# A change to a kernel

A Trainium2 kernel in Tile. Each change is traced through the code before it is run; then its result is given, and at the end why.

## The inputs

From the reference program:

~~~python
kernel_name = 'mk_gps_d2_gnn_r16_e8e491'
~~~

The reference program's inputs, by name, type and shape:

~~~text
x: float32 [625, 512]
src: int32 [10000]
dst: int32 [10000]
edge_type_2: int32 [10000]
L0_gnn_basis1: float32 [30, 512, 512]
L0_gnn_att1: float32 [2, 30]
L0_gnn_gate_w1: float32 [2, 512, 1]
L0_gnn_root1: float32 [512, 512]
L0_gnn_bias1: float32 [512]
L0_gnn_basis2: float32 [30, 512, 512]
L0_gnn_att2: float32 [2, 30]
L0_gnn_gate_w2: float32 [2, 512, 1]
L0_gnn_root2: float32 [512, 512]
L0_gnn_bias2: float32 [512]
L0_mix_kqv_w: float32 [512, 1536]
L0_mix_kqv_b: float32 [1536]
L0_mix_proj_w: float32 [512, 512]
L0_mix_proj_b: float32 [512]
L0_mix_n1_g: float32 [512]
L0_mix_n1_b: float32 [512]
L0_mix_n2_g: float32 [512]
L0_mix_n2_b: float32 [512]
L0_mix_mlp_w1: float32 [512, 512]
L0_mix_mlp_b1: float32 [512]
L0_mix_mlp_w2: float32 [512, 512]
L0_mix_mlp_b2: float32 [512]
L0_mix_w: float32 [256, 512]
L0_ffn_router_w: float32 [64, 512]
L0_ffn_w1: float32 [128, 512]
L0_ffn_b1: float32 [128]
L0_ffn_w2: float32 [512, 128]
L0_ffn_b2: float32 [512]
L1_gnn_norm1_g: float32 [512]
L1_gnn_norm1_b: float32 [512]
L1_gnn_norm2_g: float32 [512]
L1_gnn_norm2_b: float32 [512]
L1_gnn_W_conv: float32 [512, 512]
L1_gnn_b_conv: float32 [512]
L1_gnn_Wq: float32 [512, 512]
L1_gnn_Wk: float32 [512, 512]
L1_gnn_Wv: float32 [512, 512]
L1_gnn_Wo: float32 [512, 512]
L1_gnn_proj: float32 [256, 64]
L1_mix_w_qkv: float32 [1536, 512]
L1_mix_w_proj: float32 [512, 512]
L1_mix_b_proj: float32 [512]
L1_ffn_Wg: float32 [512, 8]
L1_ffn_bg: float32 [8]
L1_ffn_W1: float32 [8, 512, 2048]
L1_ffn_b1: float32 [8, 2048]
L1_ffn_W2: float32 [8, 2048, 512]
L1_ffn_b2: float32 [8, 512]
~~~

## The kernel

This version passes the check below. Parts that the changes do not touch are left out, as marked.

~~~python
from contextlib import ExitStack
import numpy as np
import concourse.bass as bass
import concourse.tile as tile
from concourse import mybir
from concourse.bass import ds
from concourse._compat import with_exitstack
F32 = mybir.dt.float32
F32R = mybir.dt.float32r
F16 = mybir.dt.float16
BF16 = mybir.dt.bfloat16
I32 = mybir.dt.int32
U32 = mybir.dt.uint32
AF = mybir.ActivationFunctionType
OP = mybir.AluOpType
AX = mybir.AxisListType
PSUM = bass.MemoryType.PSUM
N, D = 625, 512
TP, NT = 125, 5
FC, FW = 4, 628
HALF = 314
E = 10000
EP, ET = 125, 80
NB, NR = 30, 2
# ... lines 25 to 32 stand in the diff
    V, S, G, T, Q = nc.vector, nc.scalar, nc.gpsimd, nc.tensor, nc.sync
    def dump(name, ap):
        if dbg is not None:
            dbg(tc, name, ap)
    cp = ctx.enter_context(tc.tile_pool(name="cp", bufs=1))
    big = ctx.enter_context(tc.tile_pool(name="big", bufs=1))
    sm = ctx.enter_context(tc.tile_pool(name="sm", bufs=2))
# ... lines 40 to 59 stand in the diff
    tri = cp.tile([128, 128], BF16, name="tri")
# ... lines 61 to 68 stand in the diff
        Q.dma_start(t, I[name])
        return t
    def rowbias(name, tag="rb", src=None, bufs=1):
        a = I[name] if src is None else src
# ... lines 73 to 96 stand in the diff
        V.tensor_scalar_add(ve, var, eps)
        V.tensor_single_scalar(t.bitcast(I32), ve.bitcast(I32), 1, op=OP.arith_shift_right)
        V.tensor_scalar(y.bitcast(I32), t.bitcast(I32), -1.0, float(0x5F3759DF), op0=OP.mult, op1=OP.add)
        V.tensor_scalar_mul(vh, ve, -0.5)
        for _ in range(3):
            V.tensor_tensor(t, y, y, op=OP.mult)
            V.tensor_tensor(t, t, vh, op=OP.mult)
            V.scalar_tensor_tensor(y, t, 1.5, y, op0=OP.add, op1=OP.mult)
        return y
    def layernorm(src, eps, dst):
        mv = sm.tile([TP, NT, 2], F32, name="ln_mv", tag="ln_mv")
        for t in range(NT):
            st = sm.tile([TP, 6], F32, name="ln_st", tag="ln_st")
            V.bn_stats(st, src[:, t])
            V.bn_aggr(mv[:, t], st)
        rs = rsqrt(mv[:, :, 1], eps, TP, NT)
        for t in range(NT):
            V.tensor_scalar(dst[:, t], src[:, t], mv[:, t, 0:1], rs[:, t : t + 1],
                            op0=OP.subtract, op1=OP.mult)
    def pad(t):
        V.memset(f32(t)[:, :, N:FW], 0.0)
# ... lines 118 to 127 stand in the diff
            pad(hi)
            pad(lo)
        if full is not None:
            pad(full)
        for t in range(NT):
            ps = ps1("tp").rearrange("p (c n) -> p c n", c=FC)
# ... lines 134 to 142 left out
    def mm_fm(ps, pairs, m, first=True, last=True):
# ... lines 144 to 153 left out
    def mm_tm(ps, pairs, t, ncols=512):
        n = len(pairs)
        for i, ((xh, xl), (wh, wl)) in enumerate(pairs):
            for c in range(FC):
                sl = slice(TP * t, TP * t + TP)
                seq = [(xh, wh), (xh, wl), (xl, wh)]
                for j, (x, w) in enumerate(seq):
# ... lines 161 to 163 left out
        return ps[:, :, :HALF]
    def h2(ap):
        return ap.rearrange("p (h n) -> p h n", h=2)
# ... lines 167 to 179 stand in the diff
    kqvb = colbias("L0_mix_kqv_b_c", 8)
    mb1 = colbias("L0_mix_mlp_b1")
    fb1 = colbias("L0_ffn_b1", 1)
# ... lines 183 to 187 left out
    for ly in (1, 2):
        a = I[f"L0_gnn_att{ly}"]
        t = cp.tile([128, NR, NB], F32, name=f"att{ly}")
        Q.dma_start(t, bass.AP(tensor=a.tensor, offset=a.offset, ap=[[0, 128], [NB, NR], [1, NB]]))
        b = cp.tile([120, 144], F32, name=f"attbd{ly}")
        V.memset(b, 0.0)
        for r in range(NR):
            for ic in range(4):
                k = 16 + r * 64 + ic * 16
                Q.dma_start(b[ic * NB : ic * NB + NB, k : k + 1], a[r].rearrange("(b o) -> b o", o=1))
        att[ly] = (t, b)
    xn_t = ftile("xn")
# ... lines 200 to 206 stand in the diff
        def carve(p, shape, dt, at=None):
            n = -(-int(np.prod(shape)) * (4 if dt in (F32, I32) else 2) // 4)
            o = off[0] if at is None else at
            if at is None:
                off[0] += n
            t = base[:p, o : o + n]
            t = t if dt == F32 else t.bitcast(dt)
# ... lines 214 to 220 stand in the diff
        G.iota(io10, pattern=[[1, NKEY]], base=0, channel_multiplier=0,
               allow_small_or_imprecise_dtypes=True)
        ioS = carve(128, [NS], F32)
        G.iota(ioS, pattern=[[1, NS]], base=0, channel_multiplier=0,
               allow_small_or_imprecise_dtypes=True)
        io128 = carve(128, [128], F16)
        G.iota(io128, pattern=[[1, 128]], base=0, channel_multiplier=0,
               allow_small_or_imprecise_dtypes=True)
        it = carve(EP, [ET], F32)
        V.tensor_scalar(it, srcf, float(TP), None, op0=OP.is_ge)
# ... lines 231 to 238 left out
        V.scalar_tensor_tensor(key, tyf, float(NT), it, op0=OP.mult, op1=OP.add)
        oh = carve(EP, [ET, NKEY], BF16)
        V.tensor_tensor(oh, key.rearrange("p (t o) -> p t o", o=1).broadcast_to([EP, ET, NKEY]),
                        io10[:EP].rearrange("p (o k) -> p o k", o=1).broadcast_to([EP, ET, NKEY]),
                        op=OP.is_equal)
        pt = ps1("ab_tot")
        for k in range(NKEY):
# ... lines 246 to 251 stand in the diff
                        op=OP.mult)
        rk = ps2("ab_rank")
        hw = ET * NKEY // 2
        ohf = oh.rearrange("p t k -> p (t k)")
        pvf = pv.rearrange("p t k -> p (t k)")
        for h in range(2):
            T.matmul(rk[:EP, h, :hw], tri[:EP, :EP], ohf[:, hw * h : hw * h + hw], start=True, stop=False)
            T.matmul(rk[:EP, h, :hw], onesb[:ET, :EP], pvf[:, hw * h : hw * h + hw], start=False, stop=True)
        prod = carve(EP, [ET, NKEY], F32, at=0)
# ... lines 261 to 267 stand in the diff
        cm = carve(128, [1], F32)
# ... lines 269 to 282 stand in the diff
               allow_small_or_imprecise_dtypes=True)
        pk = carve(EP, [2 * ET], F16)
        pkv = pk.rearrange("p (t a) -> p t a", a=2)
# ... lines 286 to 297 left out
        for k in range(NKEY):
# ... lines 299 to 311 left out
            dst = AT[r][:TP, :, TP * i : TP * i + TP]
# ... lines 313 to 321 left out
    def dense_adjacency():
        iof = sm.tile([128, N], F32, name="iof", tag="T", bufs=3)
        G.iota(iof, pattern=[[1, N]], base=0, channel_multiplier=0, allow_small_or_imprecise_dtypes=True)
# ... lines 325 to 327 left out
        def count(part, row, col, r, dst):
# ... lines 329 to 331 left out
            with tc.For_i(0, ET) as t:
                ei = sm.tile([EP, 3], I32, name="dn_i", tag="rb", bufs=1)
# ... lines 334 to 349 left out
            Q.dma_start(dst, o)
        for part in range(NT):
            for r in range(NR):
                count(part, "dst", "src", r, ATf[r][part])
            count(part, "src", "dst", None, ASf[part])
# ... lines 355 to 362 stand in the diff
        for c in range(FC):
            ps = ps2("tp2")
            for t in range(NT):
                b, q = divmod(t, 4)
                T.transpose(ps[:, b, TP * q : TP * q + TP], tm(lnx)[:, t, 128 * c : 128 * c + 128], ident[:TP, :TP])
            full = sm.tile([128, N], F32, name="hfull", tag="T", bufs=3)
            for b, (lo, hi) in enumerate(((0, 500), (500, 625))):
# ... lines 370 to 384 stand in the diff
            W = load_w(I["L0_mix_kqv_w"][:, 512 * off : 512 * off + 512], "kqv%d" % off)
            xh, xl = fm(ftile(which + "T_hi", F32R)), fm(ftile(which + "T_lo", F32R))
            pxd = ps1(which + "_xd")
            for m in range(FC):
                ps = ps2(which + "T")
                mm_fm(ps, [(W, hT)], m)
                b = kqvb[:, 4 * off + m : 4 * off + m + 1]
                S.activation(h2(xh[:, m]), v2(ps), AF.Identity, bias=b)
                V.scalar_tensor_tensor(h2(xl[:, m]), v2(ps), b, h2(f32(xh[:, m])), op0=OP.add, op1=OP.subtract)
                sq = sm.tile([128, FW], F32, name="sq", tag="T", bufs=3)
                S.activation(h2(sq), v2(ps), AF.Square, bias=b)
                for t in range(NT):
                    T.matmul(pxd[:TP, 2 * t : 2 * t + 2], sq[:, TP * t : TP * t + TP], half_c,
                             start=m == 0 and t == 0, stop=m == FC - 1, skip_group_check=True)
# ... lines 399 to 405 stand in the diff
        kph, kpl = kp_t[:, 0], kp_t[:, 1]
        for t, ps, nx in feature_side("k", 0):
# ... lines 408 to 414 stand in the diff
            e = sm.tile([TP, 256], F32, name="kpe", tag="U", bufs=2)
            S.activation(e, ps[:TP, :256], AF.Exp, bias=nx)
            pt = ps1("qpT").rearrange("p (m n) -> p m n", m=4)
            for m in range(2):
                T.transpose(pt[:, m, :TP], e[:, 128 * m : 128 * m + 128], ident[:TP, :TP])
            sl = slice(TP * t, TP * t + TP)
            S.copy(qph[:, :, sl], pt[:, :2, :TP])
            V.tensor_tensor(qpl[:, :, sl], pt[:, :2, :TP], f32(qph[:, :, sl]), op=OP.subtract)
        VW = 514
        vh = ftile("v_hi", F32R)[:TP, : NT * VW].rearrange("p (t d) -> p t d", t=NT)
        vl = ftile("v_lo", F32R)[:TP, : NT * VW].rearrange("p (t d) -> p t d", t=NT)
        V.memset(f32(vh[:, :, 0:2]), 1.0)
        V.memset(f32(vl[:, :, 0:2]), 0.0)
# ... lines 428 to 434 stand in the diff
            S.copy(vh[:, t, 2:], vf)
            G.tensor_tensor(vl[:, t, 2:], vf, f32(vh[:, t, 2:]), op=OP.subtract)
        kv_t = ftile("kv", F32R)[:, : 4 * VW].rearrange("p (a m n) -> p a m n", a=2, m=2)
# ... lines 438 to 452 left out
        for t in range(NT):
# ... lines 454 to 461 left out
            V.tensor_scalar(den, ps[:TP, 0, 0:1], 1.0 / 256, 1e-8, op0=OP.mult, op1=OP.add)
            V.reciprocal(den, den)
            V.tensor_scalar(y[:, t, :256], ps[:TP, 0, 2:258], 1.0 / 256, den, op0=OP.mult, op1=OP.mult)
            V.tensor_scalar(y[:, t, 256:], ps[:TP, 1, :256], 1.0 / 256, den, op0=OP.mult, op1=OP.mult)
        yT = to_fm(y, "yT")
        W = load_w(I["L0_mix_proj_w"], "proj")
# ... lines 468 to 474 stand in the diff
            G.tensor_tensor(y2[:, t], y2[:, t], f32(vl[:, t, 2:]), op=OP.add)
        lny = ftile("lny")
        layernorm(y2, eps3, tm(lny))
        yT = (fm(ftile("h2T_hi", F32R)), fm(ftile("h2T_lo", F32R)))
        pad(yT[0])
        pad(yT[1])
        for c in range(FC):
            ps = ps2("tp2")
            for t in range(NT):
                b, q = divmod(t, 4)
                T.transpose(ps[:, b, TP * q : TP * q + TP], tm(lny)[:, t, 128 * c : 128 * c + 128], ident[:TP, :TP])
            full = sm.tile([128, N], F32, name="hfull", tag="T", bufs=3)
            for b, (lo, hi) in enumerate(((0, 500), (500, 625))):
# ... lines 488 to 494 stand in the diff
            ps = ps2("mlp1")
            mm_fm(ps, [(W, yT)], m)
# ... lines 497 to 507 stand in the diff
            Q.dma_start(xr, I["x"][TP * t : TP * t + TP])
# ... lines 509 to 543 stand in the diff
        gs = sm.tile([2, FW], F32, name=name + "_s", tag="T", bufs=3)
        S.activation(h2(gs), ps[:2, :, :HALF], AF.Sigmoid)
        pt = ps1(name + "_t")
        for t in range(NT):
            T.transpose(pt[:TP, 2 * t : 2 * t + 2], gs[:, TP * t : TP * t + TP], ident[:2, :2])
        g = sm.tile([TP, NT, NR], F32, name=name, tag="gate")
# ... lines 550 to 552 left out
    for ly in (1, 2):
        raw = sm.tile([128, FC, NR], F32, name="gwraw", tag="gwraw")
# ... lines 555 to 559 left out
    def gate_stationary(ly):
        wt = wtile("gate", F32R)
# ... lines 562 to 579 left out
    def aggregate(ysrc, g, r, ly):
# ... lines 581 to 587 left out
        for m in range(FC):
            ps = ps2("z")
            ms = slice(128 * m, 128 * m + 128)
            for t in range(NT):
                for j, y in enumerate((yh, yl)):
                    for h in range(2):
                        T.matmul(ps[:, h, :HALF], y[:, t, ms], AT[r][:TP, t, HALF * h : HALF * h + HALF],
                                 start=t == 0 and j == 0, stop=t == NT - 1 and j == 1)
# ... lines 596 to 621 stand in the diff
        V.tensor_tensor(hT[1][:, m], h1T[:, m], f32(hT[0][:, m]), op=OP.subtract)
    h1 = tm(ftile("h1"))
    for t in range(NT):
        ps = ps1("h1t")
        for c in range(FC):
            T.transpose(ps[:TP, 128 * c : 128 * c + 128], h1T[:, c, TP * t : TP * t + TP], ident)
        S.copy(h1[:, t], ps[:TP])
    dump("h1", h1)
    g = gates(gate_stationary(2), hT, "gate2")
# ... lines 631 to 646 stand in the diff
    dump("x1", x1)
    def ffn0(x1):
# ... lines 649 to 661 stand in the diff
        ps = ps2("rt")
        mm_fm(ps, [((hv[0][:, 0], hv[1][:, 0]), xT)], 0)
        lg = sm.tile([64, FW], F32, name="lg", tag="T", bufs=3)
        S.copy(h2(lg), ps[:64, :, :HALF])
        ps = ps2("f0")
        mm_fm(ps, [((hv[0][:, 1], hv[1][:, 1]), xT)], 0)
        full = sm.tile([128, FW], F32, name="f0full", tag="T", bufs=3)
        S.activation(h2(full), v2(ps), AF.Gelu, bias=fb1)
# ... lines 670 to 677 left out
        pr, oh, mk, pm, io64, _ = r3
        ptv = pt[:TP, :320].rearrange("p (t e) -> p t e", t=NT)
        mx = sm.tile([TP, NT], F32, name="mx", tag="mx")
        V.tensor_reduce(mx, ptv, axis=AX.X, op=OP.max)
        V.tensor_tensor(pr, ptv, mx.rearrange("p (t o) -> p t o", o=1).broadcast_to([TP, NT, 64]), op=OP.subtract)
        S.activation(pr, pr, AF.Exp)
        V.tensor_reduce(mx, pr, axis=AX.X, op=OP.add)
# ... lines 685 to 693 left out
        G.iota(io64, pattern=[[0, NT], [1, 64]], base=0, channel_multiplier=0, allow_small_or_imprecise_dtypes=True)
        V.tensor_tensor(oh, io64, ixf[:, :, 0:1].broadcast_to([TP, NT, 64]), op=OP.is_equal)
        V.tensor_tensor(mk, io64, ixf[:, :, 1:2].broadcast_to([TP, NT, 64]), op=OP.is_equal)
        V.tensor_tensor(mk, mk, oh, op=OP.add)
        mb = sm.tile([TP, NT, 64], BF16, name="mb", tag="T", bufs=3)
        V.tensor_copy(mb, mk)
        V.tensor_tensor(pm, pr, mk, op=OP.mult)
# ... lines 701 to 709 left out
        V.tensor_reduce(gk, pm, axis=AX.X, op=OP.add)
        b2 = rowbias("L0_ffn_b2")
        x2 = tm(ftile("x2"))
        for t in range(NT):
            ps = ps1("f0o")
            sl = slice(TP * t, TP * t + TP)
            for j, (a, b) in enumerate(((0, hi), (0, lo), (1, hi))):
                T.matmul(ps[:TP], ft[:, a, sl], b[:, 1024:1536], start=j == 0, stop=j == 2)
            V.tensor_tensor(x2[:, t], ps[:TP], b2, op=OP.add)
            V.scalar_tensor_tensor(x2[:, t], x2[:, t], gk[:, t : t + 1], x1[:, t], op0=OP.mult, op1=OP.add)
# ... lines 720 to 727 stand in the diff
        mv = ex.tile([128, FC, 2], F32, name=name + "_mv", tag="bn_mv", bufs=2)
        for c in range(FC):
            st = ex.tile([128, 2, 6], F32, name="bn_st", tag="bn_st", bufs=2)
            V.bn_stats(st[:, 0], src[:, c, :512])
            V.bn_stats(st[:, 1], src[:, c, 512:N])
            V.bn_aggr(mv[:, c], st)
        y = rsqrt(mv[:, :, 1], eps5, 128, FC)
# ... lines 735 to 754 stand in the diff
        for t in range(NT):
# ... lines 756 to 762 stand in the diff
        xbT = fm(ftile("xbT"))
        for c in range(FC):
            V.tensor_scalar(xbT[:, c, :N], full[:, c, :N], mv[:, c, 0:1], sc[:, c : c + 1], op0=OP.subtract, op1=OP.mult)
            S.activation(xbT[:, c, :N], xbT[:, c, :N], AF.Identity, bias=b1n[:, c : c + 1])
        xbh, xbl = tm(ftile("xb_hi", F32R)), tm(ftile("xb_lo", F32R))
# ... lines 768 to 787 left out
        with tc.If(crowded()):
            onesf = sm.tile([128, 128], F32, name="onesf", tag="U", bufs=2)
            V.memset(onesf, 1.0)
            for m in range(-1, FC):
# ... lines 792 to 803 left out
                else:
                    fl = sm.tile([128, FW], F32, name="agf", tag="T", bufs=3)
                    V.tensor_tensor(h2(fl), v2(ps), h2(rdeg), op=OP.mult)
                    S.copy(ah[:, m], fl)
                    G.tensor_tensor(al[:, m], fl, f32(ah[:, m]), op=OP.subtract)
        pre = fm(ftile("pre"))
        for m in range(FC):
            ps = ps2("conv")
# ... lines 812 to 818 stand in the diff
        pj = sm.tile([128, 256], F32, name="projT", tag="U", bufs=2)
        for k in range(2):
            Q.dma_start(pj[64 * k : 64 * k + 64], I["L1_gnn_proj"])
        hb = ex.tile([128, 2], F32, name="hb", tag="hb", bufs=1)
# ... lines 823 to 832 stand in the diff
            for m in range(FC):
                for c in range(FC):
                    T.matmul(ps[:, m], W[:, c, 128 * m : 128 * m + 128], full[:, c, :128], start=c == 0, stop=c == FC - 1)
            tq, sq = sa[:, 2 * k], sa[:, 2 * k + 1]
            S.activation(tq, ps, AF.Copy, scale=sc4)
            S.activation(sq, tq, AF.Square)
            pd = ps1("diag")
            for c in range(FC):
# ... lines 841 to 847 stand in the diff
                puv = pu.rearrange("p b (h m) -> p (b h) m", m=256)
                for hh in range(4):
                    h = 4 * hg + hh
                    po = 64 * (h % 2)
                    T.matmul(puv[:, 2 * (hh % 2) + hh // 2], tq[po : po + 64, h // 2], pj[po : po + 64], start=True, stop=True)
                mx = ex.tile([128, 4], F32, name="umax", tag="umax", bufs=2)
# ... lines 854 to 872 left out
                ev = eu[:, 4 * hg : 4 * hg + 4]
                V.tensor_scalar(ev, ev, 1.0 / 16, 1e-6, op0=OP.mult, op1=OP.add)
        W = raw_w("L1_gnn_Wv")
        ps = ps1("av")
        for c in range(FC):
            T.matmul(ps, full[:, c, :128], W[:, c], start=c == 0, stop=c == FC - 1)
# ... lines 879 to 885 stand in the diff
                T.matmul(ps[:, h // 4, 65 * (h % 4) : 65 * (h % 4) + 65],
# ... lines 887 to 893 stand in the diff
                h, mc = divmod(4 * b + k, 2)
                T.transpose(pt[:, k], expu["Wq"][:, h, 128 * mc : 128 * mc + 128], ident)
            (V.tensor_copy if b % 2 else S.copy)(qT[:, 4 * b : 4 * b + 4], pt)
        ps = ps2("attn")
# ... lines 898 to 901 left out
        at = sm.tile([128, 8, 64], F32, name="attn", tag="T", bufs=3)
# ... lines 903 to 914 left out
        W = raw_w("L1_gnn_Wo")
        ps = ps1("wo").rearrange("p (c n) -> p c n", c=FC)
# ... lines 917 to 936 left out
        W = load_w(wqkv[:, 512:1024], "mk")
# ... lines 938 to 942 left out
        W = load_w(wqkv[:, 1024:], "mv")
# ... lines 944 to 948 left out
        W = load_w(wqkv[:, :512], "mq")
# ... lines 950 to 954 left out
        ps = ps1("mkv").rearrange("p (c n) -> p c n", c=FC)
# ... lines 956 to 959 left out
        bd = sm.tile([128, FC, 128], F32, name="bd", tag="U", bufs=2)
# ... lines 961 to 971 left out
        W = load_w(I["L1_mix_w_proj"], "mproj")
        bb = ex.tile([128, FC], F32, name="bb", tag="bb", bufs=2)
        V.tensor_tensor(bb, bproj, b2n, op=OP.add)
        for m in range(FC):
            ps = ps2("mproj")
            mm_fm(ps, [(W, (oh_, ol_))], m)
            for h in range(2):
                o = pre[:, m, HALF * h : min(HALF * h + HALF, N)]
                V.scalar_tensor_tensor(o, ps[:, h, : o.shape[-1]], bb[:, m : m + 1], o, op0=OP.add, op1=OP.add)
        x3 = tm(ftile("x3"))
        for t in range(NT):
            ps = ps1("x3t")
            for c in range(FC):
# ... lines 985 to 991 stand in the diff
    xT = to_fm(tm(lx), "x4T")
    raw = ex.tile([128, FC, 8], F32, name="wg", tag="wg", bufs=1)
    Q.dma_start(raw, I["Wg"])
    bgc = ex.tile([8, 1], F32, name="bg", tag="bg", bufs=1)
    Q.dma_start(bgc, I["bg"])
    wt = wtile("wgp", F32R)
# ... lines 998 to 1001 left out
    ps = ps2("rt1")
# ... lines 1003 to 1017 left out
    G.iota(io8, pattern=[[0, NT], [1, 8]], base=0, channel_multiplier=0, allow_small_or_imprecise_dtypes=True)
# ... lines 1019 to 1028 left out
    V.tensor_tensor(mb, oh1, oh2, op=OP.add)
    V.tensor_tensor(oh2, oh2, w12[:, 1].broadcast_to([TP, NT, 8]), op=OP.mult)
    V.tensor_tensor(cmb, cmb, oh2, op=OP.add)
# ... lines 1032 to 1038 left out
    ei = ex.tile([TP, 8], U32, name="ei", tag="eidx", bufs=1)
# ... lines 1040 to 1044 left out
    cs = ex.tile([TP, 8, NT], F32, name="cs", tag="cs", bufs=1)
    for p in range(8):
        V.tensor_scalar(oh1, io8, ef[:, p : p + 1], None, op0=OP.is_equal)
        V.tensor_tensor(oh1, oh1, cmb, op=OP.mult)
# ... lines 1049 to 1054 left out
    L.close()
    dump("cs", cs)
    dump("eidx", eidx)
    dump("na", na[:, 0:1])
    with tc.tile_pool(name="fy", bufs=1, space=PSUM) as fy:
# ... lines 1060 to 1066 stand in the diff
                hi, lo = wtile("fhi", F32R), wtile("flo", F32R)
                S.copy(hi, raw.rearrange("p k w o -> p (k w o)"))
                G.tensor_tensor(lo, raw.rearrange("p k w o -> p (k w o)"), f32(hi), op=OP.subtract)
                return [w.rearrange("p (k w o) -> p k w o", k=2, w=2) for w in (hi, lo)]
# ... lines 1071 to 1076 left out
                    ht = big.tile([128, 2576], F32R, tag="F", name="hT", bufs=NF)[:, : 2 * FW]
# ... lines 1078 to 1122 left out
def layout(inputs):
# ... lines 1124 to 1134 left out
              "L1_gnn_b_conv", "L1_mix_b_proj"):
        o[k] = col(a[k])
    o["L0_mix_kqv_b_c"] = col(a["L0_mix_kqv_b"][:1024])
# ... lines 1138 to 1150 stand in the diff
    o["bg"] = a["L1_ffn_bg"].reshape(8, 1).copy()
    o["W1"] = np.ascontiguousarray(a["L1_ffn_W1"].reshape(8, 4, 128, 16, 128).transpose(0, 3, 2, 1, 4))
    o["W2"] = a["L1_ffn_W2"].reshape(8, 16, 128, 512)
    o["b1"] = np.ascontiguousarray(a["L1_ffn_b1"].reshape(8, 16, 128).transpose(0, 2, 1))
    return o
def kernel(**inputs):
# ... lines 1157 to 1160 left out
    I = {k[3:]: nc.dram_tensor(k, v.shape, mybir.dt.from_np(v.dtype), kind="ExternalInput").ap()
# ... lines 1162 to 1167 left out
~~~

## The check

Each version is built for the chip and then run in the instruction-level simulator with its race detector on. The run must end, and the outputs must be finite and agree with the reference within bounds. A version can fail by a data race, a semaphore race, a deadlock, NaN or inf, wrong values, a read of memory that it has not written, or a refusal by the build. The simulator fills memory that was never written with NaN and refuses most reads of bytes that still belong to an earlier tile. Tile gives a tile its slot at its first write; tiles of one tag take their slots in the order in which the code first writes them, while other ready work may be reordered; a deadlock over slots is found when the kernel is built. The race detector takes semaphore waits and drains, with what follows from them, as order. Queue order serves between TensorE's matmuls and transposes, except in the row-tile case below; on another engine it does not order a compute instruction's write after an earlier compute instruction's read, whatever the distance. It also counts as data races, when nothing orders them, two engines on one PSUM bank and 32-partition quadrant, reads included; two matmuls from different row tiles of one tiling mode into one bank and quadrant; and two Pool instructions in which different Q7 cores both read or both write the same 16 partitions, the cores being counted from each operand's start partition. A wait on an engine's compute instruction covers its earlier compute instructions. Most reads of SBUF or PSUM bytes last written under another tensor's name are refused, padding included.

## Change 1, to the kernel above

~~~diff
--- before.py
+++ after.py
@@ -25,8 +25,7 @@
 CAPT = 9
 NKEY = 2 * NT
 NS = NKEY * CAPT
-OD1, OD2 = 320, 352
-BLK = 8
+SPLIT = {1: (512, 512, 0, 0), 2: (512, 512, 512, 0)}
 @with_exitstack
 def gps_kernel(ctx: ExitStack, tc: tile.TileContext, I: dict, out: bass.AP, dbg=None):
     nc = tc.nc
@@ -40,20 +39,22 @@
     dram = ctx.enter_context(tc.tile_pool(name="dram", bufs=1, space=bass.MemoryType.DRAM))
     top = ExitStack()
     bp_ = []
-    NF, NW, NBAS = 8, 6, 5
+    NF, NW, NBAS = 8, 4, 5
     def ftile(name, dt=F32):
         return big.tile([128, 2576], dt, tag="F", name=name, bufs=NF)
     def fm(t):
         return t[:, : FC * FW].rearrange("p (c n) -> p c n", c=FC)
     def tm(t):
         return t[:TP, : NT * D].rearrange("p (t d) -> p t d", t=NT)
-    def wtile(name, dt=F32):
-        return big.tile([128, 2048], dt, tag="W", name=name, bufs=NW)
+    def wtile(name, dt=F32, tag="W"):
+        return big.tile([128, 2048], dt, tag=tag, name=name, bufs=NW)
+    def btile(name, n):
+        return bp_[0].tile([128, 1024], F32, tag="B", name=name, bufs=NBAS)[:, :n]
     def w4(t):
         return t.rearrange("p (c o) -> p c o", c=FC)
     def f32(ap):
         return ap.bitcast(F32)
-    jp = cp.tile([128, 128], I32, name="jp")
+    jp = sm.tile([128, 128], I32, name="jp", tag="U", bufs=2)
     G.iota(jp, pattern=[[1, 128]], base=0, channel_multiplier=-1)
     ident = cp.tile([128, 128], F32, name="ident")
     V.tensor_scalar(ident, jp, 0.0, None, op0=OP.is_equal)
@@ -61,8 +62,6 @@
     V.tensor_scalar(tri, jp, 0.0, None, op0=OP.is_gt)
     onesb = cp.tile([128, 128], BF16, name="onesb")
     V.memset(onesb, 1.0)
-    ones_r = cp.tile([128, 128], F32R, name="ones_r")
-    V.memset(f32(ones_r), 1.0)
     eps5, eps3 = 1e-5, 1e-3
     def colbias(name, n=FC):
         t = cp.tile([128, n], F32, name="c_" + name)
@@ -73,24 +72,17 @@
         t = sm.tile([128, D], F32, name="r_" + name, tag=tag, bufs=bufs)
         Q.dma_start(t[:TP], bass.AP(tensor=a.tensor, offset=a.offset, ap=[[0, TP], [1, D]]))
         return t[:TP]
-    def split_w(raw, name, lo_eng=None):
-        hi = wtile(name + "_hi", F32R)
-        lo = wtile(name + "_lo", F32R)
-        S.copy(hi, raw)
-        (lo_eng or G).tensor_tensor(lo, raw, f32(hi), op=OP.subtract)
-        return w4(hi), w4(lo)
-    def load_w(src, name, scale=None, lo_eng=None):
-        raw = wtile(name + "_raw")
-        Q.dma_start(w4(raw), src.rearrange("(c p) o -> p c o", p=128))
-        if scale is None:
-            return split_w(raw, name, lo_eng)
-        hi = wtile(name + "_hi", F32R)
-        lo = wtile(name + "_lo", F32R)
-        for c in range(FC):
-            S.activation(w4(hi)[:, c], w4(raw)[:, c], AF.Copy, scale=scale[:, c : c + 1])
-            V.scalar_tensor_tensor(w4(lo)[:, c], w4(raw)[:, c], scale[:, c : c + 1],
-                                   f32(w4(hi)[:, c]), op0=OP.mult, op1=OP.subtract)
-        return w4(hi), w4(lo)
+    def load_w(src, name, tag="W", cols=512, w=None):
+        if w is None:
+            w = w4(wtile(name + "_hi", F32R, tag)), w4(wtile(name + "_lo", F32R, tag))
+        hi, lo = w
+        for c2 in range(2):
+            raw = btile(name + "_raw", 2 * cols).rearrange("p (c o) -> p c o", c=2)
+            Q.dma_start(raw, src[256 * c2 : 256 * c2 + 256].rearrange("(c p) o -> p c o", p=128))
+            cs = slice(2 * c2, 2 * c2 + 2)
+            S.copy(hi[:, cs], raw)
+            G.tensor_tensor(lo[:, cs], raw, f32(hi[:, cs]), op=OP.subtract)
+        return hi, lo
     def rsqrt(var, eps, p, n):
         r = sm.tile([p, 4, n], F32, name="rsq", tag="rsq")
         ve, vh, y, t = (r[:, k] for k in range(4))
@@ -118,10 +110,13 @@
     L = ExitStack()
     bp_.append(top.enter_context(tc.tile_pool(name="bas", bufs=1)))
     pp = L.enter_context(tc.tile_pool(name="pp", bufs=1, space=PSUM))
+    NPB = 2
     def ps2(name):
         return pp.tile([128, 2, 512], F32, tag="mm", name=name, bufs=2)
     def ps1(name):
-        return pp.tile([128, 512], F32, tag="b", name=name, bufs=3)
+        return pp.tile([128, 512], F32, tag="b", name=name, bufs=NPB)
+    def psr(name):
+        return ps2(name)[:, 0]
     def to_fm(src, name, full=None, split=True):
         if split:
             hi, lo = fm(ftile(name + "_hi", F32R)), fm(ftile(name + "_lo", F32R))
@@ -167,13 +162,6 @@
     x_sb = ftile("x_sb")
     for t in range(NT):
         G.dma_start(tm(x_sb)[:, t], I["x"][TP * t : TP * t + TP])
-    edges = {}
-    for nm in ("src", "dst", "edge_type_2"):
-        ti = sm.tile([EP, ET], I32, name="ei_" + nm, tag="ei", bufs=1)
-        Q.dma_start(ti, I[nm].rearrange("(p t) -> p t", p=EP))
-        tf = cp.tile([EP, ET], F32, name="ef_" + nm)
-        V.tensor_copy(tf, ti)
-        edges[nm] = tf
     bias1 = colbias("L0_gnn_bias1")
     n1g, n1b = colbias("L0_mix_n1_g"), colbias("L0_mix_n1_b")
     n2g, n2b = colbias("L0_mix_n2_g"), colbias("L0_mix_n2_b")
@@ -200,7 +188,7 @@
     xn = tm(xn_t)
     layernorm(tm(x_sb), eps5, xn)
     dump("xn", xn)
-    AT = [cp.tile([128, NT, FW], F32R, name=f"AT{r}") for r in range(NR)]
+    AT = [p.tile([128, NT, FW], F32R, name=f"AT{r}") for r, p in enumerate((bp_[0], cp))]
     def build_adjacency():
         base = ftile("adj")
         off = [ET * NKEY]
@@ -214,7 +202,11 @@
             if len(shape) == 2:
                 t = t.rearrange("p (a b) -> p a b", b=shape[1])
             return t
-        srcf, dstf, tyf = edges["src"], edges["dst"], edges["edge_type_2"]
+        srcf, dstf, tyf = (carve(EP, [ET], F32) for _ in range(3))
+        for k, (tf, nm) in enumerate(((srcf, "src"), (dstf, "dst"), (tyf, "edge_type_2"))):
+            ti = carve(EP, [ET], I32, at=k * ET)
+            Q.dma_start(ti, I[nm].rearrange("(p t) -> p t", p=EP))
+            V.tensor_copy(tf, ti)
         for r in range(NR):
             V.memset(f32(AT[r])[:, :, N:FW], 0.0)
         io10 = carve(128, [NKEY], F32)
@@ -246,6 +238,7 @@
             T.matmul(pt[:ET, k : k + 1], oh[:, :, k], onesb[:EP, 0:1], start=True, stop=True)
         totb = carve(ET, [NKEY], BF16)
         V.tensor_copy(totb, pt[:ET, :NKEY])
+        pv_at = off[0]
         pv = carve(ET, [ET, NKEY], BF16)
         V.tensor_tensor(pv, tri[:ET, :ET].rearrange("p (t o) -> p t o", o=1).broadcast_to([ET, ET, NKEY]),
                         totb.rearrange("p (o k) -> p o k", o=1).broadcast_to([ET, ET, NKEY]),
@@ -261,7 +254,7 @@
         pf = prod.rearrange("p t k -> p (t k)")
         V.tensor_tensor(pf.rearrange("p (h n) -> p h n", h=2), rk[:EP, :, :hw],
                         ohf.rearrange("p (h n) -> p h n", h=2), op=OP.mult)
-        pos = carve(EP, [ET], F32)
+        pos = carve(EP, [ET], F32, at=pv_at + 0 * ET)
         V.tensor_reduce(pos, prod, axis=AX.X, op=OP.add)
         pc = ps1("ab_cnt")
         T.matmul(pc[:, :NKEY], onesb[:ET, :], totb, start=True, stop=True)
@@ -269,14 +262,14 @@
         V.tensor_reduce(cm, pc[:, :NKEY], axis=AX.X, op=OP.max)
         flag = cp.tile([128, 1], I32, name="flag")
         V.tensor_copy(flag, cm)
-        posi = carve(EP, [ET], I32)
+        posi = carve(EP, [ET], I32, at=pv_at + 1 * ET)
         V.tensor_copy(posi, pos)
         V.tensor_single_scalar(posi, posi, 7, op=OP.arith_shift_right)
-        hi = carve(EP, [ET], F32)
+        hi = carve(EP, [ET], F32, at=pv_at + 2 * ET)
         V.tensor_copy(hi, posi)
-        slo = carve(EP, [ET], F32)
+        slo = carve(EP, [ET], F32, at=pv_at + 3 * ET)
         V.scalar_tensor_tensor(slo, hi, -128.0, pos, op0=OP.mult, op1=OP.add)
-        shi = carve(EP, [ET], F32)
+        shi = carve(EP, [ET], F32, at=pv_at + 4 * ET)
         V.scalar_tensor_tensor(shi, key, float(CAPT), hi, op0=OP.mult, op1=OP.add)
         ioN = carve(128, [N + 1], F16, at=2 * NS)[:, :N]
         G.iota(ioN, pattern=[[1, N]], base=1, channel_multiplier=0,
@@ -355,8 +348,10 @@
     dump("AT0", f32(AT[0][:TP]))
     dump("AT1", f32(AT[1][:TP]))
     def mix0():
+        xn2 = tm(ftile("xn2"))
+        Q.dma_start(xn2, xn_d)
         lnx = ftile("lnx")
-        layernorm(xn, eps3, tm(lnx))
+        layernorm(xn2, eps3, tm(lnx))
         hT = (fm(ftile("hT_hi", F32R)), fm(ftile("hT_lo", F32R)))
         pad(hT[0])
         pad(hT[1])
@@ -370,15 +365,10 @@
                 S.activation(full[:, lo:hi], ps[:, b, : hi - lo], AF.Identity,
                              bias=n1b[:, c : c + 1], scale=n1g[:, c : c + 1])
             S.copy(hT[0][:, c, :N], full)
-            V.tensor_tensor(hT[1][:, c, :N], full, f32(hT[0][:, c, :N]), op=OP.subtract)
+            G.tensor_tensor(hT[1][:, c, :N], full, f32(hT[0][:, c, :N]), op=OP.subtract)
         wT = {}
-        wraw = wtile("mixw_raw")
-        ww = w4(wraw)[:, :, :256]
-        Q.dma_start(ww, I["L0_mix_w"].rearrange("(c p) o -> p c o", p=128))
         wt = wtile("mixw", F32R).rearrange("p (a c o) -> p a c o", a=2, c=FC)
-        S.copy(wt[:, 0], ww)
-        G.tensor_tensor(wt[:, 1], ww, f32(wt[:, 0]), op=OP.subtract)
-        wT = (wt[:, 0], wt[:, 1])
+        wT = load_w(I["L0_mix_w"], "mixw", cols=256, w=(wt[:, 0], wt[:, 1]))
         half_c = cp.tile([128, 2], F32, name="half_c")
         V.memset(half_c, -0.5)
         def feature_side(which, off):
@@ -399,7 +389,7 @@
             nxd = sm.tile([TP, 2 * NT], F32, name="nxd", tag="nxd")
             V.tensor_copy(nxd, pxd[:TP, : 2 * NT])
             for t in range(NT):
-                ps = ps1(which + "_w")
+                ps = psr(which + "_w")
                 mm_tm(ps[:TP, :256], [((xh, xl), wT)], t, 256)
                 yield t, ps, nxd[:, 2 * t : 2 * t + 1]
         kp_t = ftile("kp", F32R)[:TP, :2560].rearrange("p (a t m) -> p a t m", a=2, m=256)
@@ -408,7 +398,7 @@
             e = sm.tile([TP, 256], F32, name="kpe", tag="U", bufs=2)
             S.activation(e, ps[:TP, :256], AF.Exp, bias=nx)
             S.copy(kph[:, t], e)
-            V.tensor_tensor(kpl[:, t], e, f32(kph[:, t]), op=OP.subtract)
+            G.tensor_tensor(kpl[:, t], e, f32(kph[:, t]), op=OP.subtract)
         qp_t = ftile("qp", F32R)[:, : 4 * FW].rearrange("p (a m n) -> p a m n", a=2, m=2)
         qph, qpl = qp_t[:, 0], qp_t[:, 1]
         for t, ps, nx in feature_side("q", 1):
@@ -428,7 +418,7 @@
         W = load_w(I["L0_mix_kqv_w"][:, 1024:1536], "kqv2")
         vb = rowbias("L0_mix_kqv_b_v")
         for t in range(NT):
-            ps = ps1("v")
+            ps = psr("v")
             mm_tm(ps[:TP], [(hT, W)], t)
             vf = sm.tile([TP, D], F32, name="vf", tag="U", bufs=2)
             V.tensor_tensor(vf, ps[:TP], vb, op=OP.add)
@@ -468,7 +458,7 @@
         pb = rowbias("L0_mix_proj_b")
         y2 = tm(ftile("y2"))
         for t in range(NT):
-            ps = ps1("proj")
+            ps = psr("proj")
             mm_tm(ps[:TP], [(yT, W)], t)
             V.tensor_tensor(y2[:, t], ps[:TP], pb, op=OP.add)
             G.tensor_tensor(y2[:, t], y2[:, t], f32(vh[:, t, 2:]), op=OP.add)
@@ -488,7 +478,7 @@
                 S.activation(full[:, lo:hi], ps[:, b, : hi - lo], AF.Identity,
                              bias=n2b[:, c : c + 1], scale=n2g[:, c : c + 1])
             S.copy(yT[0][:, c, :N], full)
-            V.tensor_tensor(yT[1][:, c, :N], full, f32(yT[0][:, c, :N]), op=OP.subtract)
+            G.tensor_tensor(yT[1][:, c, :N], full, f32(yT[0][:, c, :N]), op=OP.subtract)
         W = load_w(I["L0_mix_mlp_w1"], "mlp1")
         gT = (fm(ftile("gT_hi", F32R)), fm(ftile("gT_lo", F32R)))
         for m in range(FC):
@@ -497,11 +487,11 @@
             full = sm.tile([128, FW], F32, name="gfull", tag="T", bufs=3)
             S.activation(h2(full), v2(ps), AF.Gelu, bias=mb1[:, m : m + 1])
             S.copy(gT[0][:, m], full)
-            V.tensor_tensor(gT[1][:, m], full, f32(gT[0][:, m]), op=OP.subtract)
+            G.tensor_tensor(gT[1][:, m], full, f32(gT[0][:, m]), op=OP.subtract)
         W = load_w(I["L0_mix_mlp_w2"], "mlp2")
         b2 = rowbias("L0_mix_mlp_b2")
         for t in range(NT):
-            ps = ps1("mlp2")
+            ps = psr("mlp2")
             mm_tm(ps[:TP], [(gT, W)], t)
             G.tensor_tensor(y2[:, t], y2[:, t], b2, op=OP.add)
             xr = sm.tile([TP, D], F32, name="xr", tag="U", bufs=2)
@@ -509,35 +499,55 @@
             G.tensor_tensor(y2[:, t], y2[:, t], xr, op=OP.add)
             V.tensor_tensor(y2[:, t], y2[:, t], ps[:TP], op=OP.add)
         return y2
-    xmix = mix0()
-    dump("xmix", xmix)
-    def relation_weights(ly, od):
-        n = D - od
+    def relation_weights(ly):
         at, abd = att[ly]
-        raws = [w4(bp_[0].tile([128, 2048], F32, tag="R", name=f"w{ly}_{r}", bufs=2)) for r in range(NR)]
-        bd, bp = I[f"basisd{ly}"], I[f"basisp{ly}"]
-        for b in range(NB):
-            for hf in range(2):
-                bt = bp_[0].tile([128, 2, od], F32, tag="B", name="bas", bufs=NBAS)
-                Q.dma_start(bt, bd[b, hf])
+        hi = [w4(wtile(f"w{ly}_{r}_hi", F32R, "WR")) for r in range(NR)]
+        lo = [w4(wtile(f"w{ly}_{r}_lo", F32R, "WR")) for r in range(NR)]
+        def on_vector(c, od):
+            acc = [pp.tile([128, 512], F32, tag="acc", name="acc", bufs=2) for r in range(NR)]
+            for b in range(0, NB, 2):
+                bt = btile("bas", 2 * od).rearrange("p (k o) -> p k o", k=2)
+                Q.dma_start(bt, I[f"bd{ly}_{c}"][b // 2])
+                for k in range(2):
+                    for r in range(NR):
+                        o, sc = acc[r][:, :od], at[:, r, b + k : b + k + 1]
+                        if b + k == 0:
+                            V.tensor_scalar(o, bt[:, k], sc, None, op0=OP.mult)
+                        else:
+                            V.scalar_tensor_tensor(o, bt[:, k], sc, o, op0=OP.mult, op1=OP.add)
+                yield
+            for r in range(NR):
+                S.copy(hi[r][:, c, :od], acc[r][:, :od])
+                V.tensor_tensor(lo[r][:, c, :od], acc[r][:, :od], f32(hi[r][:, c, :od]), op=OP.subtract)
+        def on_tensor(c, od):
+            n = D - od
+            gq = 2 if n > 256 else 4
+            for blk in range(2):
+                ps = ps1("comb")
+                for q in range(16 // gq):
+                    bt = btile("basp", gq * n)[:120].rearrange("p (g o) -> p g o", g=gq)
+                    Q.dma_start(bt, I[f"bp{ly}_{c}"][blk, q])
+                    for g in range(gq):
+                        k = q * gq + g
+                        T.matmul(ps[:, :n], abd[:, 16 - k : 144 - k], bt[:, g], start=k == 0, stop=k == 15)
+                    yield
+                p0 = 64 * blk
                 for r in range(NR):
-                    o = raws[r][:, 2 * hf : 2 * hf + 2, :od]
-                    if b == 0:
-                        V.tensor_scalar(o, bt, at[:, r, b : b + 1], None, op0=OP.mult)
-                    else:
-                        V.scalar_tensor_tensor(o, bt, at[:, r, b : b + 1], o, op0=OP.mult, op1=OP.add)
-        for blk in range(BLK if n else 0):
-            ps = pp.tile([128, 512], F32, tag="cb", name="comb", bufs=1)
-            for hf in range(4):
-                bt = bp_[0].tile([120, 4, n], F32, tag="B", name="basp", bufs=NBAS)
-                Q.dma_start(bt, bp[blk, hf])
-                for g in range(4):
-                    gg = hf * 4 + g
-                    T.matmul(ps[:, :n], abd[:, 16 - gg : 144 - gg], bt[:, g], start=gg == 0, stop=gg == 15)
-            for r in range(NR):
-                p0 = 64 * (blk % 2)
-                S.copy(raws[r][p0 : p0 + 64, blk // 2, od:], ps[64 * r : 64 * r + 64, :n])
-        return raws
+                    full = sm.tile([128, FW], F32, name="cfull", tag="T", bufs=3)[p0 : p0 + 64, :n]
+                    S.copy(full, ps[64 * r : 64 * r + 64, :n])
+                    S.copy(hi[r][p0 : p0 + 64, c, od:], full)
+                    G.tensor_tensor(lo[r][p0 : p0 + 64, c, od:], full, f32(hi[r][p0 : p0 + 64, c, od:]), op=OP.subtract)
+        def chain(f, todo):
+            for c, od in todo:
+                yield from f(c, od)
+        a = chain(on_vector, [(c, od) for c, od in enumerate(SPLIT[ly]) if od])
+        b = chain(on_tensor, [(c, od) for c, od in enumerate(SPLIT[ly]) if od < D])
+        live = [a, b]
+        while live:
+            for g in list(live):
+                if next(g, 0) == 0:
+                    live.remove(g)
+        return [(hi[r], lo[r]) for r in range(NR)]
     def gates(gw, XT, name):
         ps = ps2(name)
         mm_fm(ps, [(gw, XT)], 0)
@@ -596,26 +606,26 @@
             S.copy(h2(zh[:, m]), v2(ps))
             V.tensor_tensor(h2(zl[:, m]), v2(ps), h2(f32(zh[:, m])), op=OP.subtract)
         return zh, zl
-    xm_d = dram.tile([TP, NT, D], F32, name="xm_d")
-    Q.dma_start(xm_d, xmix)
-    raws = relation_weights(1, OD1)
     xT = to_fm(xn, "xnT")
     g = gates(gate_stationary(1), xT, "gate1")
     xn_d = dram.tile([TP, NT, D], F32, name="xn_d")
     Q.dma_start(xn_d, xn)
     Z = [aggregate(xn, g, r, 1) for r in range(NR)]
+    Wroot = load_w(I["L0_gnn_root1"], "root1")
+    Wr = relation_weights(1)
     with tc.If(crowded()):
         dense_adjacency()
         for r in range(NR):
             aggregate_dense(xn_d, g, r, Z[r])
-    Wroot = load_w(I["L0_gnn_root1"], "root1")
-    Wr = [split_w(raws[r].rearrange("p c o -> p (c o)"), f"w1_{r}") for r in range(NR)]
     h1T = fm(ftile("h1T"))
     for m in range(FC):
         ps = ps2("h1")
         mm_fm(ps, [(Wroot, xT), (Wr[0], Z[0]), (Wr[1], Z[1])], m)
         S.activation(h2(h1T[:, m]), v2(ps), AF.Relu, bias=bias1[:, m : m + 1])
-    raws = relation_weights(2, OD2)
+    xmix = mix0()
+    dump("xmix", xmix)
+    xm_d = dram.tile([TP, NT, D], F32, name="xm_d")
+    Q.dma_start(xm_d, xmix)
     hT = (fm(ftile("h1T_hi", F32R)), fm(ftile("h1T_lo", F32R)))
     for m in range(FC):
         S.copy(hT[0][:, m], h1T[:, m])
@@ -631,16 +641,25 @@
     h1_d = dram.tile([TP, NT, D], F32, name="h1_d")
     Q.dma_start(h1_d, h1)
     Z = [aggregate(h1, g, r, 2) for r in range(NR)]
+    Wroot = load_w(I["L0_gnn_root2"], "root2")
+    Wr = relation_weights(2)
     with tc.If(crowded()):
         for r in range(NR):
             aggregate_dense(h1_d, g, r, Z[r])
-    Wroot = load_w(I["L0_gnn_root2"], "root2")
-    Wr = [split_w(raws[r].rearrange("p c o -> p (c o)"), f"w2_{r}") for r in range(NR)]
+    G.tensor_tensor(AT[0][:TP, :, :N], f32(AT[0][:TP, :, :N]), f32(AT[1][:TP, :, :N]), op=OP.add)
+    AS = AT[1]
+    for i in range(NT):
+        ps = ps2("as")
+        for jt in range(NT):
+            b, q = divmod(jt, 4)
+            T.transpose(ps[:TP, b, TP * q : TP * q + TP], f32(AT[0][:TP, jt, TP * i : TP * i + TP]), ident[:TP, :TP])
+        S.copy(AS[:TP, i, :500], ps[:TP, 0, :500])
+        S.copy(AS[:TP, i, 500:N], ps[:TP, 1, :TP])
     x1 = tm(ftile("x1"))
     Q.dma_start(x1, xm_d)
     bias2 = rowbias("L0_gnn_bias2")
     for t in range(NT):
-        ps = ps1("x1")
+        ps = psr("x1")
         mm_tm(ps[:TP], [(hT, Wroot), (Z[0], Wr[0]), (Z[1], Wr[1])], t)
         G.tensor_tensor(x1[:, t], x1[:, t], bias2, op=OP.add)
         V.tensor_tensor(x1[:, t], x1[:, t], ps[:TP], op=OP.add)
@@ -649,13 +668,13 @@
         lx = ftile("ln2")
         layernorm(x1, eps5, tm(lx))
         xT = to_fm(tm(lx), "x1T")
-        raw = wtile("f0raw")
+        raw = wtile("f0raw", tag="WR")
         rw = raw[:, :1024].rearrange("p (a c o) -> p a c o", a=2, c=FC)
         for k in range(2):
             Q.dma_start(rw[:, 0, :, 64 * k : 64 * k + 64], I["L0_ffn_router_w"].rearrange("(c p) o -> p c o", p=128))
         Q.dma_start(rw[:, 1], I["L0_ffn_w1"].rearrange("(c p) o -> p c o", p=128))
         Q.dma_start(raw[:, 1024:1536], I["L0_ffn_w2"])
-        hi, lo = wtile("f0hi", F32R), wtile("f0lo", F32R)
+        hi, lo = wtile("f0hi", F32R, "WR"), wtile("f0lo", F32R, "WR")
         S.copy(hi[:, :1536], raw[:, :1536])
         G.tensor_tensor(lo[:, :1536], raw[:, :1536], f32(hi[:, :1536]), op=OP.subtract)
         hv = [w[:, :1024].rearrange("p (a c o) -> p a c o", a=2, c=FC) for w in (hi, lo)]
@@ -720,8 +739,14 @@
         return x2
     x2 = ffn0(x1)
     dump("x2", x2)
+    L.close()
     top.close()
     ex = ctx.enter_context(tc.tile_pool(name="ex", bufs=1))
+    L = ctx.enter_context(ExitStack())
+    pp = L.enter_context(tc.tile_pool(name="pp1", bufs=1, space=PSUM))
+    NPB = 4
+    def btile(name, n):
+        return ex.tile([128, 1024], F32, tag="B", name=name, bufs=2)[:, :n]
     def xtile(name, dt=F32):
         return ex.tile([128, 2576], dt, tag="X", name=name, bufs=1)
     def bn_cols(src, g, name):
@@ -735,20 +760,11 @@
         sc = ex.tile([128, FC], F32, name=name + "_sc", tag="bn_sc", bufs=2)
         V.tensor_tensor(sc, y, g, op=OP.mult)
         return mv, sc
-    def layer1(x2):
+    def layer1(x2, AS):
         lx = ftile("ln3")
         layernorm(x2, eps5, tm(lx))
         full = fm(xtile("xn3T"))
         xT = to_fm(tm(lx), "x3T", full=full)
-        G.tensor_tensor(AT[0][:TP, :, :N], f32(AT[0][:TP, :, :N]), f32(AT[1][:TP, :, :N]), op=OP.add)
-        AS = AT[1]
-        for i in range(NT):
-            ps = ps2("as")
-            for jt in range(NT):
-                b, q = divmod(jt, 4)
-                T.transpose(ps[:TP, b, TP * q : TP * q + TP], f32(AT[0][:TP, jt, TP * i : TP * i + TP]), ident[:TP, :TP])
-            S.copy(AS[:TP, i, :500], ps[:TP, 0, :500])
-            S.copy(AS[:TP, i, 500:N], ps[:TP, 1, :TP])
         ones_r = sm.tile([128, 128], F32R, name="ones_r", tag="U", bufs=2)
         V.memset(f32(ones_r), 1.0)
         ps = ps2("deg")
@@ -756,7 +772,7 @@
             for h in range(2):
                 T.matmul(ps[:, h, :HALF], ones_r[:TP], AS[:TP, t, HALF * h : HALF * h + HALF],
                          start=t == 0, stop=t == NT - 1)
-        rdeg = wtile("rdeg")[:, :FW]
+        rdeg = ex.tile([128, FW], F32, name="rdeg", tag="rdeg", bufs=1)
         V.tensor_scalar_max(h2(rdeg), v2(ps), 1.0)
         V.reciprocal(rdeg, rdeg)
         mv, sc = bn_cols(full, g1, "bn1")
@@ -812,7 +828,7 @@
             mm_fm(ps, [(Wc, (ah, al))], m)
             S.activation(h2(pre[:, m]), v2(ps), AF.Relu, bias=bconv[:, m : m + 1])
         def raw_w(name):
-            w = wtile(name)
+            w = wtile(name, tag="WR")
             Q.dma_start(w4(w), I[name].rearrange("(c p) o -> p c o", p=128))
             return w4(w)
         sc4 = 64.0 ** -0.25
@@ -823,10 +839,8 @@
         V.memset(hb, 0.0)
         V.memset(hb[0:64, 0:1], 0.5)
         V.memset(hb[64:128, 1:2], 0.5)
-        sa = wtile("att_small").rearrange("p (k c n) -> p k c n", k=4, c=FC)
+        sa = wtile("att_small", tag="WR").rearrange("p (k c n) -> p k c n", k=4, c=FC)
         expu = {}
-        def ytile(name):
-            return ex.tile([128, 2048], F32, tag="Y", name=name, bufs=2)
         for k, nm in enumerate(("Wq", "Wk")):
             W = raw_w("L1_gnn_" + nm)
             ps = ps1(nm).rearrange("p (c n) -> p c n", c=FC)
@@ -841,7 +855,7 @@
                 T.matmul(pd[:, 2 * c : 2 * c + 2], sq[:, c], hb, start=True, stop=True)
             dg = ex.tile([128, 8], F32, name="dg", tag="dg", bufs=2)
             V.tensor_copy(dg, pd[:, :8])
-            eu = ytile("expu" + nm).rearrange("p (h m) -> p h m", h=8)
+            eu = wtile("expu" + nm, tag="WR").rearrange("p (h m) -> p h m", h=8)
             expu[nm] = eu
             for hg in range(2):
                 pu = ps2("u")
@@ -879,7 +893,7 @@
         av = sm.tile([128, 8, 65], F32, name="av", tag="T", bufs=3)
         V.memset(av[:, :, 64:65], 1.0)
         S.copy(av[:, :, :64], ps.rearrange("p (h d) -> p h d", h=8))
-        kv = wtile("att_kv")[:, : 2 * 8 * 65].rearrange("p (m h d) -> p m h d", m=2, h=8)
+        kv = wtile("att_kv", tag="WR")[:, : 2 * 8 * 65].rearrange("p (m h d) -> p m h d", m=2, h=8)
         for mc in range(2):
             ps = ps2("akv")
             for h in range(8):
@@ -887,7 +901,7 @@
                          expu["Wk"][:, h, 128 * mc : 128 * mc + 128], av[:, h], start=True, stop=True)
             for b in range(2):
                 S.copy(kv[:, mc, 4 * b : 4 * b + 4], ps[:, b, :260].rearrange("p (h d) -> p h d", h=4))
-        qT = wtile("att_qT").rearrange("p (k n) -> p k n", n=128)
+        qT = wtile("att_qT", tag="WR").rearrange("p (k n) -> p k n", n=128)
         for b in range(4):
             pt = ps1("qfT").rearrange("p (k n) -> p k n", n=128)
             for k in range(4):
@@ -985,7 +999,7 @@
                 T.transpose(ps[:TP, 128 * c : 128 * c + 128], pre[:, c, TP * t : TP * t + TP], ident)
             V.tensor_tensor(x3[:, t], x2[:, t], ps[:TP], op=OP.add)
         return x3
-    x3 = layer1(x2)
+    x3 = layer1(x2, AS)
     dump("x3", x3)
     lx = ftile("ln4")
     layernorm(x3, eps5, tm(lx))
@@ -1060,7 +1074,7 @@
         def expert(e, wts, b1, b2):
             ys = [fy.tile([128, 512], F32, tag="y", name=f"y{t}", bufs=5) for t in range(NT)]
             def hidden(f2):
-                raw = wtile("fraw").rearrange("p (k w o) -> p k w o", k=2, w=2)
+                raw = wtile("fraw", tag="WR").rearrange("p (k w o) -> p k w o", k=2, w=2)
                 for k in range(2):
                     Q.dma_start(raw[:, k, 0], I["W1"][ds(e, 1), 2 * f2 + k].rearrange("e p c j -> (e p) (c j)"))
                     Q.dma_start(raw[:, k, 1], I["W2"][ds(e, 1), 2 * f2 + k].rearrange("e p o -> (e p) o"))
@@ -1138,13 +1152,19 @@
     o["L0_mix_kqv_b_v"] = a["L0_mix_kqv_b"][1024:].copy()
     for k in ("L0_mix_w", "L0_ffn_router_w", "L0_ffn_w1", "L0_ffn_w2", "L1_gnn_proj", "L1_mix_w_qkv", "L1_mix_w_proj"):
         o[k] = np.ascontiguousarray(a[k].T)
-    for ly, od in ((1, OD1), (2, OD2)):
+    for ly in (1, 2):
         b = a[f"L0_gnn_basis{ly}"]
-        o[f"basisd{ly}"] = np.ascontiguousarray(
-            b[:, :, :od].reshape(NB, 2, 2, 128, od).transpose(0, 1, 3, 2, 4))
-        n = D - od
-        o[f"basisp{ly}"] = np.ascontiguousarray(
-            b[:, :, od:].reshape(NB, BLK, 4, 4, 4, n).transpose(1, 3, 2, 0, 4, 5).reshape(BLK, 4, 120, 4, n))
+        for c, od in enumerate(SPLIT[ly]):
+            bc = b[:, 128 * c : 128 * c + 128]
+            if od:
+                o[f"bd{ly}_{c}"] = np.ascontiguousarray(
+                    bc[:, :, :od].reshape(NB // 2, 2, 128, od).transpose(0, 2, 1, 3))
+            n = D - od
+            if n:
+                gq = 2 if n > 256 else 4
+                o[f"bp{ly}_{c}"] = np.ascontiguousarray(
+                    bc[:, :, od:].reshape(NB, 2, 4, 16 // gq, gq, n).transpose(1, 3, 2, 0, 4, 5)
+                    .reshape(2, 16 // gq, 120, gq, n))
         g = a[f"L0_gnn_gate_w{ly}"].reshape(2, 4, 128)
         o[f"gate{ly}"] = np.ascontiguousarray(g.transpose(2, 1, 0))
     o["Wg"] = np.ascontiguousarray(a["L1_ffn_Wg"].reshape(4, 128, 8).transpose(1, 0, 2))
~~~

### Trace

**Step 1. Inventory, in diff order.**
- Constants: `SPLIT` replaces `OD1, OD2, BLK`.
- Tags: `NW` goes 6 to 4 and `wtile` gains a tag. `btile` is new. `jp` moves to tag "U", and the `cp` copy of `ones_r` goes.
- `load_w`: two half loads through "B". `split_w` is removed.
- PSUM: "b" has 2 bufs, `psr` takes half of an "mm" tile, "acc" has 2, and "cb" goes.
- `AT[0]` lives in `bas`. The edge lists are carved from `adj`, and five carves move onto `pv`.
- `mix0` runs after `h1T` and reads `xn_d`. Several `lo` subtractions move to G.
- `relation_weights` is rewritten, `AS` is built earlier, and `L`, `pp`, `NPB`, `btile` are rebound.
- Layer 1 uses tag "WR" and `rdeg` moves to `ex`. `layout` emits `bd{ly}_{c}` and `bp{ly}_{c}`.

**Step 2. PSUM banks.** First phase: "mm" 2 x 2 = 4, "b" 2, "acc" 2, which is 8 of 8. After `L.close()`: "mm" 4 and `NPB = 4`, which is 8 again. `ps1`, `ps2` and `load_w` look up `pp`, `NPB` and `btile` in the enclosing function at call time, so the rebinding reaches them. The later `L.close()` closes the new stack before `fy`.

**Step 3. SBUF bytes per partition.**
- Removed: two W slots 16384, two R slots 16384, B 5 x 3072 = 15360, three `ef_` 960, `ei` 320, `jp` 512, `ones_r` 512. Sum 50432.
- Added: four WR slots 32768 and B 5 x 4096 = 20480. Sum 53248. The growth is 2816.
- Visible total: F 82432, W and WR 65536, B 20480, two AT 25120, `ident`, `tri`, `onesb` 1024, `att` and `attbd` 1632, T 7536, U 4096, rb 2048. Sum 209904.
- Against about 208 KiB that leaves about 2,900 for the small columns and statistics tiles, mostly 16 to 96 bytes each. Some allocations stand in lines left out, so the total cannot be completed. The visible part fits with a thin margin.
- After `top.close()`, 33040 bytes come free. The second phase drops Y (16384) and adds B 8192 and `rdeg` 2512.

**Step 4. Carves.** `off` starts at 800. The three edge lists take 800 to 1040, while `ti` uses words 0, 80, 160 up to 240. `prod` at 0 is written later, after `ti` is read. `pv` is `[80, 10]` in BF16, 400 words, and the five new placements take 5 x 80 = 400, exactly its extent. Could `pos` overwrite `pv` too soon? `pos` reduces `prod`, which reads both halves of `rk`, whose matmuls are the readers of `pv`. That chain closes it. Net change in words is +240 - 400.

**Step 5. `relation_weights`, vector side.** For c=0, `b` is 0, 2, ..., 28, and `bt` is `[128, 2, 512]`, 4096 bytes. `bd1_0` is `(15, 128, 2, 512)`, so `[b // 2]` matches. The first trip writes `o` by `tensor_scalar`. The others take one SBUF tensor and one PSUM tensor, fp32 in and out, within the rule of one PSUM tensor input. Do S and V meet on an `acc` bank at the end? The V subtraction reads `hi`, which `S.copy` wrote from that bank, so it waits. The c=1 accumulators wait for release.

**Step 6. Tensor side.** n=512 gives `gq=2`, q 0 to 7, k 0 to 15. `abd[:, 16-k:144-k]` puts the coefficient at row `64r + 16ic + k`. The layout's row is `64blk + 16ic + q*gq + g`, and its partition is `30ic + b`. These agree for k=0, k=7 and k=15. `start` is at 0, `stop` at 15, in one bank. Layer 2 takes this path for c=3 only. `next(g, 0) == 0` removes only a finished generator, since a yield gives None.

**Step 7. Pool operands at partition 64.** At blk=1, `G.tensor_tensor(lo[r][p0 : p0 + 64, ...])` starts at 64, so cores 0 to 3 serve partitions 64 to 127, which a full-height Pool instruction gives to cores 4 to 7. Is each such pair ordered?
- Before it: the root's last G reads `raw` in "B". With five slots and at least eight `basp` loads per block, a DMA likely reuses that slot; one that does waited on G, and T, S, G follow.
- After it in layer 1: `(Wr[1], Z[1])` makes T wait on the last `lo`, but the `mixw` subtraction needs only its DMA and `S.copy`.
- After it in layer 2: the AT addition needs only the T readers.
- Between stands `with tc.If(crowded())`. The printed lines do not settle whether its boundary orders Pool with Pool. Bytes do not overlap, so the hazard is only the core-crossing rule. This stays open.

**Step 8. F slots (8).** The second `aggregate`: `xn`, `xT` 2, Z0 2, y 2 is 7, `zh` 8, and `zl` takes `xn`'s slot, whose last reads precede. In `mix0`, `h1T` takes the place that `xn` held. At `v`: `h1T`, `hT` 2, `kp`, `qp`, `vh`, `vl` is 7, and `kv` 8. The printed parts show no cycle.

**Step 9. W and WR slots (4 each).** `mixw` 1, k pair 3; the q pair needs k's release, and k's readers precede. Attention on WR: Wq, `sa`, expuWq, Wk fill four, and expuWk takes the freed Wq. Then `sa`, both expu and Wv are four; `att_kv` and `att_qT` follow as `sa` and Wv end. `ffn0` uses three. Lines 1078 to 1122 are left out.

**Step 10. Moved reads.** `xn_d` is written before `mix0()` is called. `AT[0]` is last read by the `as` transposes, before `top.close()`, and `AS` is `AT[1]` in `cp` with its zero padding kept. `rdeg` is written in full through `h2`. Each new G subtraction reads SBUF only, so the ban on Pool in PSUM is kept. `psr` gives `[128, 512]`, one bank. Callers printed for `load_w` pass no dropped argument.

**Step 11. Weighing.** Shapes, layouts, banks and slot orders close. Two risks remain: the Pool work at partition 64 beside full-height Pool work, and the thin SBUF margin. Neither is shown to fail. The riskiest new access by value is the combination written to `hi[r][p0 : p0 + 64, c, od:]`, closed by the `transpose(1, 3, 2, 0, 4, 5)` layout. A pass is forecast, with a data race as the main alternative.

Verdict before the run: it passes the check (chance of passing: 62 in 100).

### Result

The version passed the check.

## Why change 1 passed

A near version deadlocked:

~~~text
DeadlockException: Deadlock detected!
Tile z1_lo_1514 (needed by I-1537, InstTensorTensor from kernel.py::605) is waiting for a slot of tag 'F' of pool 'big' (bufs=8); all of that tag's slots are held by xnT_hi_1315, xnT_lo_1316, xn_138, yg_hi_1501, yg_lo_1502, z0_hi_1407, z0_lo_1408, z1_hi_1513.
Tile z_1561 (needed by I-1562, InstMatmult from kernel.py::602) is waiting for a slot of tag 'mm' of pool 'pp' (bufs=2); all of that tag's slots are held by z_1515, z_1538.
Tile kqv0_lo_3174 (needed by I-3178, InstTensorTensor from kernel.py::84) is waiting for a slot of tag 'W' of pool 'big' (bufs=4); all of that tag's slots are held by kqv0_hi_3173, mixw_3161, root1_hi_1607, root1_lo_1608.
[cut]
~~~

From that version to this one:

~~~diff
--- before.py
+++ after.py
@@ -349,6 +349,8 @@
     dump("AT1", f32(AT[1][:TP]))
     def mix0():
+        xn2 = tm(ftile("xn2"))
+        Q.dma_start(xn2, xn_d)
         lnx = ftile("lnx")
-        layernorm(xn, eps3, tm(lnx))
+        layernorm(xn2, eps3, tm(lnx))
         hT = (fm(ftile("hT_hi", F32R)), fm(ftile("hT_lo", F32R)))
         pad(hT[0])
~~~

The easiest place to break was tag "F" during the second `aggregate`. Its eight slots then hold `xn`, the `xnT` pair, the `z0` pair, the `yg` pair and `z1_hi`. The write of `z1_lo` needs a ninth tile, so one of the eight must be released.

The near version's message lists exactly these holders. There `mix0` still ran `layernorm(xn, eps3, tm(lnx))`. That read comes after both aggregates in the code, and its result goes to `lnx`, another F tile, which is first written after `z1_lo` and `h1T`. Tiles of one tag are first written in code order, so the read that would release `xn` stood behind `z1_lo`, which itself waited for a slot.

The other two printed lines likely follow from this. `z_1515` and `z_1538` cannot be evacuated fully without `z1_lo`, and `root1_hi` and `root1_lo` wait for the h1 matmuls.

In this version `Q.dma_start(xn2, xn_d)` reloads the values from DRAM, where `Q.dma_start(xn_d, xn)` put them before the aggregates. The last SBUF reads of `xn` in the printed lines are then that store and the second aggregate's inputs, so its slot can pass to `z1_lo`. `xn2` is first written after h1T, when older F tiles can go.

The deciding rule, a slot being taken at first write and kept until the last reader, comes from the checker's description and the message. The near version gives no program, so nothing reaches a chip.

The trace in hindsight. Step 8 decided it: it counts `zh` as the eighth tile and says `zl` "takes `xn`'s slot, whose last reads precede". It does not quote `Q.dma_start(xn2, xn_d)`, the line that makes this true; step 10 only notes that `xn_d` is written first.

Step 8's "`h1T` takes the place that `xn` held" is about the count in `mix0`; by its own count `z1_lo` takes `xn`'s slot. `h1T` is the seventh tile beside the `xnT`, `z0` and `z1` pairs, so it fits once the `yg` pair ends.

The byte sums of step 3 recount correctly. The pass settles that the space fits and that the detector reports nothing on step 7's Pool pairs in this run; it settles nothing about them on a chip. Steps 3, 8 and 9 leaned on left-out lines.

To carry over. When a computation is moved after code that fills a slot-limited tag, count the tag at its fullest point and include every older tile that the moved code still reads. A reload from a DRAM copy written beforehand ends that hold.
